# A change to a kernel

A Trainium2 kernel in raw Bass. Each change is traced through the code before it is run; then its result is given, and at the end why.

## The inputs

From the reference program:

~~~python
kernel_name = 'mk_prb_d1_jaxref_r8_664e59'
_drawn_inputs = setup_inputs
def setup_inputs(seed: int=0):
    np.random.seed(seed)
    _w = jnp.asarray
    def _L0_attn_setup():
        import jax, jax.numpy as jnp
        import numpy as np
        ALPHA = 0.99
        EMBED_DIM = 128
        SEQ_LEN = 256
        BATCH = 4
        key = jax.random.key(seed)
        k1, k2, k3 = jax.random.split(key, 3)
        x = jax.random.normal(k1, (BATCH, SEQ_LEN, EMBED_DIM), dtype=jnp.float32)
        scale = 1.0 / np.sqrt(EMBED_DIM)
        W_qkv = jax.random.uniform(k2, (3 * EMBED_DIM, EMBED_DIM), dtype=jnp.float32, minval=-scale, maxval=scale)
        b_qkv = jax.random.uniform(k3, (3 * EMBED_DIM,), dtype=jnp.float32, minval=-scale, maxval=scale)
        return {'x': x, 'W_qkv': W_qkv, 'b_qkv': b_qkv}
    _L0_attn_in = _L0_attn_setup()
    def _L0_ffn_setup():
        import jax, jax.numpy as jnp
        import numpy as np
        B, K, D = (128, 32, 128)
        E = 32
        H = int(D * 0.25)
        def _rsqrt_uniform(key, shape, d):
            bound = d ** (-0.5)
            return jax.random.uniform(key, shape, jnp.float32, -bound, bound)
        key = jax.random.key(seed)
        ks = jax.random.split(key, 7)
        return {'x': jax.random.normal(ks[0], (B, K, D), jnp.float32), 'router_w': _rsqrt_uniform(ks[1], (E, D), D), 'router_b': _rsqrt_uniform(ks[2], (E,), D), 'weights1': _rsqrt_uniform(ks[3], (E, D, H), H), 'bias1': _rsqrt_uniform(ks[4], (E, H), H), 'weights2': _rsqrt_uniform(ks[5], (E, H, D), D), 'bias2': _rsqrt_uniform(ks[6], (E, D), D)}
    _L0_ffn_in = _L0_ffn_setup()
    _d = {'L0_attn_x': _L0_attn_in['x'], 'L0_attn_W_qkv': _L0_attn_in['W_qkv'], 'L0_attn_b_qkv': _L0_attn_in['b_qkv'], 'L0_ffn_router_w': _L0_ffn_in['router_w'], 'L0_ffn_router_b': _L0_ffn_in['router_b'], 'L0_ffn_weights1': _L0_ffn_in['weights1'], 'L0_ffn_bias1': _L0_ffn_in['bias1'], 'L0_ffn_weights2': _L0_ffn_in['weights2'], 'L0_ffn_bias2': _L0_ffn_in['bias2']}
    _x0 = _d['L0_attn_x']
    _d['L0_attn_x'] = jax.random.normal(jax.random.fold_in(jax.random.key(seed), 1), (8, 256, 128), dtype=_x0.dtype)
    del _x0
    return _d
def setup_inputs(seed=0):
    import zlib
    import numpy as np
    out = dict(_drawn_inputs(seed))
    spreads = {}
    factors = {'L0_ffn_bias1': 8.0, 'L0_ffn_bias2': 3.534}
    for name, (base, spread) in spreads.items():
        noise = np.random.default_rng([zlib.crc32(name.encode()), seed]).standard_normal(out[name].shape)
        drawn = base * np.exp(spread * noise) if base else spread * noise
        out[name] = jnp.asarray(drawn.astype(out[name].dtype))
    for name, factor in factors.items():
        out[name] = (out[name] * factor).astype(out[name].dtype)
    return out
~~~

## The kernel

This version passes the check below.

~~~python
from contextlib import ExitStack
import numpy as np
import concourse.bass as bass
from concourse import mybir
F32 = mybir.dt.float32
F32R = mybir.dt.float32r
BF16 = mybir.dt.bfloat16
ALU = mybir.AluOpType
ACT = mybir.ActivationFunctionType
AX = mybir.AxisListType
P = 128
D = 128
SEQ = 256
BATCH = 8
TOK = BATCH * SEQ
GT = 512
NG = TOK // GT
NT = GT // P
NS = GT // SEQ
E = 32
H = 32
EB = P // H
NB = E // EB
VW = D + E + 1
ALPHA = 0.99
EPS = 1e-5
TAIL = 6
LEAD = 4
W1_FIRST = 2 * P
C_ID = 0
C_DESC = C_ID + P
C_EXPERT = C_DESC + E
C_INDEX = C_EXPERT + NB
C_MASK = C_INDEX + 1
C_W = C_MASK + SEQ
A_Q, A_K = 0, D
A_BQ = 2 * D
A_BK = A_BQ + 1
A_V = A_BK + 1
A_R = A_V + D
A_W = A_R + E
def shape_constants():
    c = np.zeros((P, C_W), np.float32)
    j, i = np.arange(P)[:, None], np.arange(SEQ)[None, :]
    decay = np.float32(ALPHA) ** np.maximum(i - j, 0).astype(np.float32)
    c[:, C_MASK:C_W] = np.where(i >= j, decay / np.float32(np.sqrt(D)), 0)
    c[:, C_ID:C_DESC] = np.eye(P)
    c[:, C_DESC:C_EXPERT] = E - np.arange(E)
    c[:, C_EXPERT:C_INDEX] = EB * np.arange(NB)[None, :] + np.arange(P)[:, None] // H
    c[0:E, C_INDEX] = np.arange(E)
    return c
def wait(eng, sem, value):
    if isinstance(value, int) and value <= 0:
        return
    eng.wait_ge(sem, value)
def build(nc, x_d, xT_d, wattn_d, bvr_d, w1_d, w2_d, b1_d, b2_d, const_d, out_d):
    with ExitStack() as ctx:
        def sb(name, shape, dt=F32):
            return ctx.enter_context(nc.sbuf_tensor(name, shape, dt))
        def ps(name, shape=(P, GT), dt=F32):
            return ctx.enter_context(nc.psum_tensor(name, list(shape), dt))
        def sem(name):
            return ctx.enter_context(nc.semaphore(name))
        const = sb("const", [P, C_W])
        ident_bf = sb("ident_bf", [P, P], BF16)
        wattn = sb("wattn", [P, A_W])
        w1 = sb("w1", [P, E * H])
        w1_hi = sb("w1_hi", [P, E * H], F32R)
        w1_lo = sb("w1_lo", [P, E * H], F32R)
        w2 = sb("w2", [P, NB * D])
        w2_hi = sb("w2_hi", [P, NB * D], F32R)
        w2_lo = sb("w2_lo", [P, NB * D], F32R)
        row_w = sb("row_w", [P, VW])
        row_b = sb("row_b", [P, VW])
        g_hi = sb("g_hi", [P, D], F32R)
        g_lo = sb("g_lo", [P, D], F32R)
        u_col = sb("u_col", [P, 1])
        bqk = sb("bqk", [P, 1])
        ones = sb("ones", [P, P])
        minus_half = sb("minus_half", [P, NG * NT])
        warm = sb("warm", [P, 1])
        b1_col = sb("b1_col", [P, NB])
        b2 = sb("b2", [P, D])
        b2_rest = sb("b2_rest", [P, D])
        b2_rest2 = sb("b2_rest2", [P, D])
        b2_parts = sb("b2_parts", [P, D], BF16)
        index_w = sb("index_w", [P, P], BF16)
        x = sb("x", [P, TOK])
        xT_hi = sb("xT_hi", [P, TOK], F32R)
        xT_lo = sb("xT_lo", [P, TOK], F32R)
        route = sb("route", [P, TOK], BF16)
        index = sb("index", [P, TOK], BF16)
        x_byT = sb("x_byT", [P, TOK])
        attT = sb("attT", [P, TOK])
        stats = sb("stats", [P, NG * NT, 6])
        mv = sb("mv", [P, NG * NT, 2])
        var_eps = sb("var_eps", [P, NG * NT])
        rstd = sb("rstd", [P, NG * NT])
        outT = sb("outT", [P, TOK])
        xn = sb("xn", [P, NT, D])
        xT = sb("xT", [P, NT, P])
        v = sb("v", [P, NT, D])
        route_rows = sb("route_rows", [P, NT, E + 1])
        v_hi = sb("v_hi", [P, NS, D], F32R)
        v_lo = sb("v_lo", [P, NS, D], F32R)
        keyT = sb("keyT", [P, NT, P])
        keyT_hi = sb("keyT_hi", [P, NS, P], F32R)
        keyT_lo = sb("keyT_lo", [P, NS, P], F32R)
        top = sb("top", [P, NT])
        is_top = sb("is_top", [P, NT, E])
        rank = sb("rank", [P, NT, E])
        top_rank = sb("top_rank", [P, NT])
        onehot = sb("onehot", [P, NT, 4, E], BF16)
        sc0 = sb("sc0", [P, NS, SEQ])
        sc0_hi = sb("sc0_hi", [P, NS, SEQ], F32R)
        sc0_lo = sb("sc0_lo", [P, NS, SEQ], F32R)
        sc1 = sb("sc1", [P, NS, P])
        RH = NB
        hid = sb("hid", [P, RH, GT])
        routed = sb("routed", [P, RH, GT])
        hid_hi = sb("hid_hi", [P, RH, GT], F32R)
        hid_lo = sb("hid_lo", [P, RH, GT], F32R)
        RP = 2
        ps_hid = [ps(f"ps_hid{i}") for i in range(RP)]
        ps_y = ps("ps_y")
        ps_xk = ps("ps_xk")
        ps_a = ps("ps_a")
        ps_b = ps("ps_b")
        ps_att = ps("ps_att")
        ps_route = ps("ps_route")
        x0_in, x1_in, xrest_in, xT_in, wattn_in, bvr_in, w1_in, w2_in, const_in, b1_in, b2_in, wvr_in, \
            mask_in = [
            sem(n) for n in ("x0_in", "x1_in", "xrest_in", "xT_in", "wattn_in", "bvr_in", "w1_in", "w2_in", "const_in",
                             "b1_in", "b2_in", "wvr_in", "mask_in")]
        b2_split, index_w_ready, half_set = [sem(n) for n in ("b2_split", "index_w_ready", "half_set")]
        ones_ready, warm_ready, bqk_ready, setup_mm, rowb_c = [
            sem(n) for n in ("ones_ready", "warm_ready", "bqk_ready", "setup_mm", "rowb_c")]
        g_hi_ready, g_lo_ready, roww_ready, u_ready, ident_ready = [
            sem(n) for n in ("g_hi_ready", "g_lo_ready", "roww_ready", "u_ready", "ident_ready")]
        w1_hi_ready, w1_first_ready, w1_lo_ready, w2_hi_ready, w2_lo_ready = [
            sem(n) for n in ("w1_hi_ready", "w1_first_ready", "w1_lo_ready", "w2_hi_ready", "w2_lo_ready")]
        stats_step = sem("stats_step")
        eps_ready = sem("eps_ready")
        rstd_ready = sem("rstd_ready")
        xn_ready = sem("xn_ready")
        xT_mm = sem("xT_mm")
        xT_ready = sem("xT_ready")
        xT_hi_ready = sem("xT_hi_ready")
        xT_lo_ready = sem("xT_lo_ready")
        rows_mm = sem("rows_mm")
        route_rows_ready = sem("route_rows_ready")
        v_ready = sem("v_ready")
        v_hi_ready = sem("v_hi_ready")
        v_lo_ready = sem("v_lo_ready")
        key_mm = sem("key_mm")
        key_ready = sem("key_ready")
        key_hi_ready = sem("key_hi_ready")
        key_lo_ready = sem("key_lo_ready")
        argmax_step = sem("argmax_step")
        onehot_ready = sem("onehot_ready")
        route_mm = sem("route_mm")
        route_ready = sem("route_ready")
        index_mm = sem("index_mm")
        index_ready = sem("index_ready")
        sc_mm = sem("sc_mm")
        sc_ready = sem("sc_ready")
        sc_hi_ready = sem("sc_hi_ready")
        sc_lo_ready = sem("sc_lo_ready")
        att_mm = sem("att_mm")
        att_ready = sem("att_ready")
        out_ready = sem("out_ready")
        half_mm = sem("half_mm")
        half_ready = sem("half_ready")
        out_stored = sem("out_stored")
        hid_mm = sem("hid_mm")
        hid_ready = sem("hid_ready")
        routed_ready = sem("routed_ready")
        hid_hi_ready = sem("hid_hi_ready")
        hid_lo_ready = sem("hid_lo_ready")
        tail_lo_ready = sem("tail_lo_ready")
        hid_used = sem("hid_used")
        def cols(t, n):
            return t[:, bass.ts(n, GT)]
        def half(t, h):
            return t[:, (NG - 1) * GT + h * GT // 2:(NG - 1) * GT + (h + 1) * GT // 2]
        def last_y(h):
            return (ps_y, ps_xk)[h][:, 0:GT // 2]
        block = ctx.enter_context(nc.Block())
        @block.sync
        def _(sp):
            sp.dma_start(x[:, 0:GT], x_d[:, 0:GT]).then_inc(x0_in, 16)
            sp.dma_start(const[:, 0:C_MASK], const_d[:, 0:C_MASK]).then_inc(const_in, 16)
            sp.dma_start(w1[:], w1_d).then_inc(w1_in, 16)
            sp.dma_start(x[:, GT:2 * GT], x_d[:, GT:2 * GT]).then_inc(x1_in, 16)
            sp.dma_start(w2[:], w2_d).then_inc(w2_in, 16)
            sp.dma_start(b1_col[:], b1_d).then_inc(b1_in, 16)
            sp.dma_start(b2[:], b2_d).then_inc(b2_in, 16)
            sp.dma_start(const[:, C_MASK:], const_d[:, C_MASK:]).then_inc(mask_in, 16)
            sp.dma_start(x[:, 2 * GT:], x_d[:, 2 * GT:]).then_inc(xrest_in, 16)
            sp.dma_start(x_byT[:], xT_d).then_inc(xT_in, 16)
            with sp.Fori(0, NG - 1) as n:
                sp.wait_ge(out_ready, n + 2)
                sp.dma_start(cols(out_d, n), cols(outT, n)).then_inc(out_stored, 16)
            for h in range(2):
                sp.wait_ge(half_ready, h + 1)
                sp.dma_start(half(out_d, h), half(outT, h)).then_inc(out_stored, 16)
            sp.wait_ge(out_stored, 16 * (NG + 1))
        @block.gpsimd
        def _(pool):
            pool.memset(ones[:], 1.0).then_inc(ones_ready, 1)
            pool.memset(minus_half[:], -0.5).then_inc(half_set, 1)
            pool.dma_start(row_b[:, 0:D + E], bvr_d.partition_broadcast(P)).then_inc(bvr_in, 16)
            def hidden_lo(g, b):
                wait(pool, hid_hi_ready, g * NB + b + 1)
                pool.tensor_tensor(hid_lo[:, b % RH, :], routed[:, b % RH, :], hid_hi[:, b % RH, :].bitcast(F32),
                                   ALU.subtract).then_inc(hid_lo_ready, 1)
            def norm_scale(n):
                tiles = slice(n * NT, (n + 1) * NT)
                pool.wait_ge(eps_ready, n + 1)
                pool.tensor_tensor(rstd[:, tiles], var_eps[:, tiles], minus_half[:, tiles],
                                   ALU.pow).then_inc(rstd_ready, 1)
            def split_values(n):
                wait(pool, v_hi_ready, n + 1)
                wait(pool, att_mm, n)
                pool.tensor_tensor(v_lo[:], v[:, 0:NT:2, :], v_hi[:].bitcast(F32),
                                   ALU.subtract).then_inc(v_lo_ready, 1)
            def split_keys(n):
                wait(pool, key_hi_ready, n + 1)
                wait(pool, sc_mm, n)
                pool.tensor_tensor(keyT_lo[:], keyT[:, 0:NT:2, :], keyT_hi[:].bitcast(F32),
                                   ALU.subtract).then_inc(key_lo_ready, 1)
            def split_scores(n):
                wait(pool, sc_hi_ready, n + 1)
                wait(pool, att_mm, n)
                pool.tensor_tensor(sc0_lo[:], sc0[:], sc0_hi[:].bitcast(F32),
                                   ALU.subtract).then_inc(sc_lo_ready, 1)
            pool.sem_inc(hid_lo_ready, RH)
            pool.wait_ge(half_set, 1)
            norm_scale(0)
            pool.wait_ge(w1_hi_ready, 2)
            pool.tensor_tensor(w1_lo[:, W1_FIRST:], w1[:, W1_FIRST:], w1_hi[:, W1_FIRST:].bitcast(F32),
                               ALU.subtract).then_inc(w1_lo_ready, 1)
            norm_scale(1)
            pool.wait_ge(w2_hi_ready, 1)
            pool.tensor_tensor(w2_lo[:], w2[:], w2_hi[:].bitcast(F32), ALU.subtract).then_inc(w2_lo_ready, 1)
            split_keys(0)
            split_values(0)
            norm_scale(2)
            for b in range(LEAD):
                hidden_lo(0, b)
            norm_scale(3)
            with pool.Fori(0, NG - 1) as g:
                n = g + 1
                split_scores(g)
                hidden_lo(g, 4)
                hidden_lo(g, 5)
                split_values(n)
                split_keys(n)
                hidden_lo(g, 6)
                hidden_lo(g, 7)
                for b in range(LEAD):
                    hidden_lo(n, b)
            split_scores(NG - 1)
            for b in range(LEAD, TAIL):
                hidden_lo(NG - 1, b)
        @block.scalar
        def _(act):
            act.dma_start(wattn[:, 0:A_V], wattn_d[:, 0:A_V]).then_inc(wattn_in, 16)
            act.dma_start(wattn[:, A_V:], wattn_d[:, A_V:]).then_inc(wvr_in, 16)
            def hidden_relu(g, b):
                wait(act, hid_mm, g * NB + b + 1)
                wait(act, routed_ready, g * NB + b + 1)
                act.activation(hid[:, b % RH, :], ps_hid[b % RP][:], ACT.Relu,
                               bias=b1_col[:, b:b + 1]).then_inc(hid_ready, 1)
            def hidden_hi(g, b):
                wait(act, routed_ready, g * NB + b + 1 + RH)
                wait(act, hid_used, g * NB + b + 1)
                act.activation(hid_hi[:, b % RH, :], routed[:, b % RH, :], ACT.Copy).then_inc(hid_hi_ready, 1)
            def evacuate_x(n):
                wait(act, xT_mm, n + 1)
                wait(act, sc_mm, n)
                act.activation(xT[:], ps_xk[:], ACT.Copy).then_inc(xT_ready, 1)
                act.activation(cols(xT_hi, n), ps_xk[:], ACT.Copy).then_inc(xT_hi_ready, 1)
            def value_hi(n):
                wait(act, v_ready, 2 * n + 2)
                wait(act, att_mm, n)
                act.activation(v_hi[:], v[:, 0:NT:2, :], ACT.Copy).then_inc(v_hi_ready, 1)
            def evacuate_keys(n):
                wait(act, key_mm, n + 1)
                wait(act, sc_mm, n)
                wait(act, key_lo_ready, n)
                if isinstance(n, int) and n == 0:
                    act.wait_ge(u_ready, 1)
                act.activation(keyT[:], ps_xk[:], ACT.Identity, bias=u_col[:]).then_inc(key_ready, 1)
                act.activation(keyT_hi[:], ps_xk[:].rearrange("p (t k) -> p t k", t=NT)[:, 0:NT:2, :],
                               ACT.Identity, bias=u_col[:]).then_inc(key_hi_ready, 1)
            def evacuate_route(n):
                wait(act, route_mm, n + 1)
                act.activation(cols(route, n), ps_route[:, 0:GT // 2].bitcast(BF16), ACT.Copy).then_inc(route_ready, 1)
            def evacuate_index(n):
                wait(act, index_mm, n + 1)
                act.activation(cols(index, n), ps_route[:], ACT.Copy).then_inc(index_ready, 1)
            def scores_hi(n):
                wait(act, sc_ready, n + 1)
                wait(act, att_mm, n)
                act.activation(sc0_hi[:], sc0[:], ACT.Copy).then_inc(sc_hi_ready, 1)
            act.wait_ge(ones_ready, 1)
            act.activation(warm[:], ones[:, 0:1], ACT.Relu).then_inc(warm_ready, 1)
            act.sem_inc(hid_ready, RP)
            act.wait_ge(setup_mm, 1)
            act.activation(u_col[:], ps_route[:, D:D + 1], ACT.Copy).then_inc(u_ready, 1)
            act.activation(row_w[:, D + E:VW], ps_route[:, D + 1:D + 2], ACT.Copy).then_inc(roww_ready, 1)
            act.wait_ge(wvr_in, 16)
            act.activation(row_w[:, 0:D + E], wattn[:, A_V:A_W], ACT.Copy).then_inc(roww_ready, 1)
            act.activation(row_b[:, D + E:VW], ps_route[:, D + 2:D + 3], ACT.Copy).then_inc(rowb_c, 1)
            act.activation(g_hi[:], ps_route[:, 0:D], ACT.Copy).then_inc(g_hi_ready, 1)
            act.wait_ge(w1_in, 16)
            act.activation(w1_hi[:, 0:W1_FIRST], w1[:, 0:W1_FIRST], ACT.Copy).then_inc(w1_hi_ready, 1)
            act.activation(w1_hi[:, W1_FIRST:], w1[:, W1_FIRST:], ACT.Copy).then_inc(w1_hi_ready, 1)
            evacuate_x(0)
            act.wait_ge(w2_in, 16)
            act.activation(w2_hi[:], w2[:], ACT.Copy).then_inc(w2_hi_ready, 1)
            evacuate_keys(0)
            act.wait_ge(b1_in, 16)
            hidden_relu(0, 0)
            evacuate_route(0)
            hidden_relu(0, 1)
            evacuate_index(0)
            value_hi(0)
            hidden_relu(0, 2)
            hidden_relu(0, 3)
            for b in range(LEAD):
                hidden_hi(0, b)
            with act.Fori(0, NG - 1) as g:
                n = g + 1
                hidden_relu(g, 4)
                evacuate_x(n)
                hidden_relu(g, 5)
                scores_hi(g)
                hidden_hi(g, 4)
                hidden_hi(g, 5)
                hidden_relu(g, 6)
                value_hi(n)
                evacuate_keys(n)
                evacuate_route(n)
                hidden_hi(g, 6)
                hidden_relu(g, 7)
                hidden_relu(n, 0)
                evacuate_index(n)
                hidden_hi(g, 7)
                hidden_relu(n, 1)
                hidden_hi(n, 0)
                hidden_relu(n, 2)
                hidden_hi(n, 1)
                hidden_relu(n, 3)
                hidden_hi(n, 2)
                hidden_hi(n, 3)
            hidden_relu(NG - 1, 4)
            hidden_relu(NG - 1, 5)
            scores_hi(NG - 1)
            hidden_relu(NG - 1, 6)
            hidden_hi(NG - 1, 4)
            hidden_relu(NG - 1, 7)
            for b in range(5, NB):
                hidden_hi(NG - 1, b)
        @block.vector
        def _(dve):
            def hidden_routed(g, b):
                wait(dve, hid_ready, g * NB + b + 1 + RP)
                wait(dve, hid_lo_ready, g * NB + b + 1)
                dve.scalar_tensor_tensor(routed[:, b % RH, :], cols(index, g),
                                         const[:, C_EXPERT + b:C_EXPERT + b + 1], hid[:, b % RH, :],
                                         ALU.is_equal, ALU.mult).then_inc(routed_ready, 1)
            def tail_lo(b):
                dve.wait_ge(hid_hi_ready, (NG - 1) * NB + b + 1)
                dve.tensor_tensor(hid_lo[:, b % RH, :], routed[:, b % RH, :], hid_hi[:, b % RH, :].bitcast(F32),
                                  ALU.subtract).then_inc(tail_lo_ready, 1)
            def norm_stats(n):
                tiles = range(n * NT, (n + 1) * NT)
                for t in tiles:
                    last = dve.bn_stats(stats[:, t, :], x[:, t * P:(t + 1) * P])
                last.then_inc(stats_step, 1)
                dve.wait_ge(stats_step, 2 * n + 1)
                for t in tiles:
                    last = dve.bn_aggr(mv[:, t, :], stats[:, t, :])
                last.then_inc(stats_step, 1)
                dve.wait_ge(stats_step, 2 * n + 2)
                tiles = slice(tiles.start, tiles.stop)
                dve.tensor_scalar(var_eps[:, tiles], mv[:, tiles, 1], EPS, None, ALU.add).then_inc(eps_ready, 1)
            def norm_apply(n):
                wait(dve, rstd_ready, n + 1)
                wait(dve, xT_mm, n)
                for t in range(NT):
                    dve.tensor_scalar(xn[:, t, :], x[:, bass.ds(n * GT + t * P, P)],
                                      mv[:, bass.ds(n * NT + t, 1), 0],
                                      rstd[:, bass.ds(n * NT + t, 1)], ALU.subtract,
                                      ALU.mult).then_inc(xn_ready, 1)
            def split_x(n):
                wait(dve, xT_hi_ready, n + 1)
                dve.tensor_tensor(cols(xT_lo, n), ps_xk[:], cols(xT_hi, n).bitcast(F32),
                                  ALU.subtract).then_inc(xT_lo_ready, 1)
            def evacuate_route_rows(n):
                wait(dve, rows_mm, n + 1)
                for k, bank in enumerate((ps_a, ps_b)):
                    dve.tensor_tensor(route_rows[:, 2 * k:2 * k + 2, :],
                                      bank[:].rearrange("p (t c) -> p t c", t=2)[:, :, D:VW],
                                      row_b[:, D:VW].unsqueeze(1).broadcast_to([P, 2, E + 1]),
                                      ALU.add).then_inc(route_rows_ready, 1)
            def evacuate_values(n):
                wait(dve, rows_mm, n + 1)
                wait(dve, att_mm, n)
                wait(dve, v_lo_ready, n)
                for k, bank in enumerate((ps_a, ps_b)):
                    dve.tensor_tensor(v[:, 2 * k:2 * k + 2, :],
                                      bank[:].rearrange("p (t c) -> p t c", t=2)[:, :, 0:D],
                                      row_b[:, 0:D].unsqueeze(1).broadcast_to([P, 2, D]),
                                      ALU.add).then_inc(v_ready, 1)
            def rank_top(n):
                logits = route_rows[:, :, 0:E]
                wait(dve, route_rows_ready, 2 * n + 2)
                dve.tensor_reduce(top[:], logits, AX.X, ALU.max).then_inc(argmax_step, 1)
                wait(dve, argmax_step, 5 * n + 1)
                dve.tensor_tensor(is_top[:], logits, top[:].unsqueeze(2).broadcast_to([P, NT, E]),
                                  ALU.is_equal).then_inc(argmax_step, 1)
                wait(dve, argmax_step, 5 * n + 2)
                dve.tensor_tensor(rank[:], is_top[:],
                                  const[:, C_DESC:C_EXPERT].unsqueeze(1).broadcast_to([P, NT, E]),
                                  ALU.mult).then_inc(argmax_step, 1)
            def one_hot(n):
                wait(dve, argmax_step, 5 * n + 3)
                dve.tensor_reduce(top_rank[:], rank[:], AX.X, ALU.max).then_inc(argmax_step, 1)
                wait(dve, argmax_step, 5 * n + 4)
                wait(dve, route_mm, n)
                dve.tensor_tensor(onehot[:, :, 0, :], rank[:], top_rank[:].unsqueeze(2).broadcast_to([P, NT, E]),
                                  ALU.is_equal).then_inc(argmax_step, 1)
                wait(dve, argmax_step, 5 * n + 5)
                dve.tensor_copy(onehot[:, :, 1:4, :], onehot[:, :, 0:1, :].broadcast_to([P, NT, 3, E]))\
                   .then_inc(onehot_ready, 1)
            def mask_scores(n):
                wait(dve, sc_mm, n + 1)
                wait(dve, att_mm, n)
                wait(dve, sc_lo_ready, n)
                for s in range(NS):
                    dve.scalar_tensor_tensor(sc0[:, s, :], ps_a[:, s * SEQ:(s + 1) * SEQ],
                                             route_rows[:, 2 * s, E:], const[:, C_MASK:C_MASK + SEQ],
                                             ALU.add, ALU.mult)
                for s in range(NS):
                    last = dve.scalar_tensor_tensor(sc1[:, s, :], ps_b[:, s * P:(s + 1) * P],
                                                    route_rows[:, 2 * s + 1, E:], const[:, C_MASK:C_MASK + P],
                                                    ALU.add, ALU.mult)
                last.then_inc(sc_ready, 1)
            def add_attention(n):
                wait(dve, att_mm, n + 1)
                dve.tensor_tensor(cols(attT, n), ps_att[:], cols(x_byT, n), ALU.add).then_inc(att_ready, 1)
            def combine_half(h):
                if h == 0:
                    wait(dve, att_ready, NG)
                wait(dve, half_mm, h + 1)
                dve.scalar_tensor_tensor(half(outT, h), last_y(h), 0.0, half(attT, h), ALU.max,
                                         ALU.add).then_inc(half_ready, 1)
            def combine(g):
                wait(dve, att_ready, g + 1)
                wait(dve, hid_used, RH + NB * (g + 1))
                dve.scalar_tensor_tensor(cols(outT, g), ps_y[:], 0.0, cols(attT, g), ALU.max,
                                         ALU.add).then_inc(out_ready, 1)
            dve.sem_inc(routed_ready, RH)
            dve.sem_inc(out_ready, 1)
            dve.wait_ge(x0_in, 16)
            norm_stats(0)
            dve.wait_ge(wattn_in, 16)
            dve.tensor_tensor(bqk[:], wattn[:, A_BQ:A_BK], wattn[:, A_BK:A_V], ALU.mult).then_inc(bqk_ready, 1)
            dve.wait_ge(const_in, 16)
            dve.tensor_copy(ident_bf[:], const[:, C_ID:C_DESC]).then_inc(ident_ready, 1)
            dve.tensor_copy(index_w[:], const[:, C_INDEX:C_MASK].broadcast_to([P, P])).then_inc(index_w_ready, 1)
            norm_apply(0)
            dve.wait_ge(g_hi_ready, 1)
            dve.tensor_tensor(g_lo[:], ps_route[:, 0:D], g_hi[:].bitcast(F32), ALU.subtract).then_inc(g_lo_ready, 1)
            dve.wait_ge(w1_hi_ready, 1)
            dve.tensor_tensor(w1_lo[:, 0:W1_FIRST], w1[:, 0:W1_FIRST], w1_hi[:, 0:W1_FIRST].bitcast(F32),
                              ALU.subtract).then_inc(w1_first_ready, 1)
            dve.wait_ge(x1_in, 16)
            norm_stats(1)
            split_x(0)
            dve.wait_ge(b2_in, 16)
            dve.tensor_copy(b2_parts[:], b2[:]).then_inc(b2_split, 1)
            dve.wait_ge(b2_split, 1)
            dve.tensor_tensor(b2_rest[:], b2[:], b2_parts[:], ALU.subtract).then_inc(b2_split, 1)
            dve.wait_ge(b2_split, 2)
            dve.tensor_copy(b2_parts[2 * E:, :], b2_rest[2 * E:, :]).then_inc(b2_split, 1)
            dve.wait_ge(b2_split, 3)
            dve.tensor_tensor(b2_rest2[3 * E:, :], b2_rest[3 * E:, :], b2_parts[3 * E:, :],
                              ALU.subtract).then_inc(b2_split, 1)
            dve.wait_ge(b2_split, 4)
            dve.tensor_copy(b2_parts[3 * E:, :], b2_rest2[3 * E:, :]).then_inc(b2_split, 1)
            dve.wait_ge(bvr_in, 16)
            dve.wait_ge(rowb_c, 1)
            evacuate_route_rows(0)
            rank_top(0)
            one_hot(0)
            evacuate_values(0)
            dve.wait_ge(xrest_in, 16)
            norm_stats(2)
            dve.wait_ge(index_ready, 1)
            for b in range(LEAD):
                hidden_routed(0, b)
            norm_stats(3)
            dve.wait_ge(mask_in, 16)
            dve.wait_ge(xT_in, 16)
            with dve.Fori(0, NG - 1) as g:
                n = g + 1
                norm_apply(n)
                mask_scores(g)
                hidden_routed(g, 4)
                hidden_routed(g, 5)
                split_x(n)
                evacuate_route_rows(n)
                rank_top(n)
                one_hot(n)
                evacuate_values(n)
                hidden_routed(g, 6)
                add_attention(g)
                hidden_routed(g, 7)
                dve.wait_ge(index_ready, n + 1)
                for b in range(LEAD):
                    hidden_routed(n, b)
                combine(g)
            mask_scores(NG - 1)
            for b in range(LEAD, NB):
                hidden_routed(NG - 1, b)
            tail_lo(6)
            add_attention(NG - 1)
            tail_lo(7)
            combine_half(0)
            combine_half(1)
        @block.tensor
        def _(pe):
            ident = const[:, C_ID:C_DESC]
            def hidden(g, b):
                w = slice(b * P, (b + 1) * P)
                acc = ps_hid[b % RP][:]
                wait(pe, hid_ready, g * NB + b + 1)
                wait(pe, xT_lo_ready, g + 1)
                pe.matmul(acc, w1_hi[:, w], cols(xT_hi, g), start=True, stop=False)
                pe.matmul(acc, w1_hi[:, w], cols(xT_lo, g), start=False, stop=False)
                pe.matmul(acc, w1_lo[:, w], cols(xT_hi, g), start=False, stop=True).then_inc(hid_mm, 1)
            def output(g, b):
                w = slice(b * D, (b + 1) * D)
                if b == 0:
                    wait(pe, out_ready, g + 1)
                    pe.matmul(ps_y[:], b2_parts[:], cols(route, g), start=True, stop=False)
                wait(pe, hid_hi_ready, g * NB + b + 1)
                pe.matmul(ps_y[:], w2_hi[:, w], hid_hi[:, b % RH, :], start=False, stop=False)
                pe.matmul(ps_y[:], w2_lo[:, w], hid_hi[:, b % RH, :], start=False, stop=False)
                wait(pe, hid_lo_ready, g * NB + b + 1 + RH)
                pe.matmul(ps_y[:], w2_hi[:, w], hid_lo[:, b % RH, :], start=False,
                          stop=b == NB - 1).then_inc(hid_used, 1)
            def last_output(b):
                w = slice(b * D, (b + 1) * D)
                halves = [slice(h * GT // 2, (h + 1) * GT // 2) for h in range(2)]
                if b == 0:
                    wait(pe, out_ready, NG)
                    wait(pe, key_hi_ready, NG)
                    for h in range(2):
                        pe.matmul(last_y(h), b2_parts[:], half(route, h), start=True, stop=False)
                wait(pe, hid_hi_ready, (NG - 1) * NB + b + 1)
                if b < NB - 1:
                    for h, half_cols in enumerate(halves):
                        pe.matmul(last_y(h), w2_hi[:, w], hid_hi[:, b, half_cols], start=False, stop=False)
                    for h, half_cols in enumerate(halves):
                        pe.matmul(last_y(h), w2_lo[:, w], hid_hi[:, b, half_cols], start=False, stop=False)
                if b >= TAIL:
                    wait(pe, tail_lo_ready, b - TAIL + 1)
                else:
                    wait(pe, hid_lo_ready, (NG - 1) * NB + b + 1 + RH)
                for h, half_cols in enumerate(halves):
                    if b == NB - 1:
                        pe.matmul(last_y(h), w2_hi[:, w], hid_hi[:, b, half_cols], start=False, stop=False)
                        pe.matmul(last_y(h), w2_lo[:, w], hid_hi[:, b, half_cols], start=False, stop=False)
                    product = pe.matmul(last_y(h), w2_hi[:, w], hid_lo[:, b, half_cols], start=False,
                                        stop=b == NB - 1)
                    if b == NB - 1:
                        product.then_inc(half_mm, 1)
            def transpose_x(n):
                wait(pe, key_hi_ready, n)
                for t in range(NT):
                    wait(pe, xn_ready, NT * n + t + 1)
                    last = pe.transpose(ps_xk[:, t * P:(t + 1) * P], xn[:, t, :], ident)
                last.then_inc(xT_mm, 1)
            def row_products(n):
                wait(pe, xT_ready, n + 1)
                wait(pe, sc_ready, n)
                for t in range(NT):
                    bank = (ps_a, ps_b)[t // 2]
                    last = pe.matmul(bank[:, (t % 2) * SEQ:(t % 2) * SEQ + VW], xT[:, t, :], row_w[:],
                                     start=True, stop=True)
                last.then_inc(rows_mm, 1)
            def key_products(n):
                wait(pe, xT_lo_ready, n + 1)
                wait(pe, xT_ready, n + 1)
                pe.matmul(ps_xk[:], g_hi[:], cols(xT_hi, n), start=True, stop=False)
                pe.matmul(ps_xk[:], g_hi[:], cols(xT_lo, n), start=False, stop=False)
                pe.matmul(ps_xk[:], g_lo[:], cols(xT_hi, n), start=False, stop=True).then_inc(key_mm, 1)
            def transpose_route(n):
                wait(pe, onehot_ready, n + 1)
                wait(pe, index_ready, n)
                for t in range(NT):
                    last = pe.transpose(ps_route[:, t * (P // 2):(t + 1) * (P // 2)].bitcast(BF16),
                                        onehot[:, t].rearrange("p q e -> p (q e)"), ident_bf[:])
                last.then_inc(route_mm, 1)
            def spread_index(n):
                wait(pe, route_ready, n + 1)
                pe.matmul(ps_route[:], index_w[:], cols(route, n), start=True, stop=True).then_inc(index_mm, 1)
            def score_products(n):
                wait(pe, key_lo_ready, n + 1)
                wait(pe, route_rows_ready, 2 * n + 2)
                wait(pe, v_ready, 2 * n + 2)
                for s in range(NS):
                    xs_hi = xT_hi[:, bass.ds(n * GT + s * SEQ, SEQ)]
                    xs_lo = xT_lo[:, bass.ds(n * GT + s * SEQ, SEQ)]
                    acc = ps_a[:, s * SEQ:(s + 1) * SEQ]
                    pe.matmul(acc, keyT_hi[:, s, :], xs_hi, start=True, stop=False)
                    pe.matmul(acc, keyT_hi[:, s, :], xs_lo, start=False, stop=False)
                    pe.matmul(acc, keyT_lo[:, s, :], xs_hi, start=False, stop=True)
                for s in range(NS):
                    last = pe.matmul(ps_b[:, s * P:(s + 1) * P], keyT[:, 2 * s + 1, :], xT[:, 2 * s + 1, :],
                                     start=True, stop=True)
                last.then_inc(sc_mm, 1)
            def attention_products(n):
                wait(pe, sc_lo_ready, n + 1)
                wait(pe, v_lo_ready, n + 1)
                wait(pe, att_ready, n)
                for s in range(NS):
                    acc = ps_att[:, s * SEQ:(s + 1) * SEQ]
                    pe.matmul(acc, v_hi[:, s, :], sc0_hi[:, s, :], start=True, stop=False)
                    pe.matmul(acc, v_hi[:, s, :], sc0_lo[:, s, :], start=False, stop=False)
                    pe.matmul(acc, v_lo[:, s, :], sc0_hi[:, s, :], start=False, stop=False)
                    last = pe.matmul(ps_att[:, s * SEQ + P:(s + 1) * SEQ], v[:, 2 * s + 1, :], sc1[:, s, :],
                                     start=False, stop=True)
                last.then_inc(att_mm, 1)
            pe.wait_ge(wattn_in, 16)
            wq, wk = wattn[:, A_Q:A_K], wattn[:, A_K:A_BQ]
            pe.matmul(ps_route[:, 0:D], wk, wq, start=True, stop=True)
            pe.matmul(ps_route[:, D:D + 1], wq, wattn[:, A_BK:A_V], start=True, stop=True)
            pe.matmul(ps_route[:, D + 1:D + 2], wk, wattn[:, A_BQ:A_BK], start=True, stop=True)
            pe.wait_ge(bqk_ready, 1)
            pe.wait_ge(ones_ready, 1)
            pe.matmul(ps_route[:, D + 2:D + 3], ones[:], bqk[:], start=True, stop=True).then_inc(setup_mm, 1)
            pe.sem_inc(hid_used, RH)
            pe.wait_ge(const_in, 16)
            transpose_x(0)
            pe.wait_ge(roww_ready, 2)
            row_products(0)
            pe.wait_ge(g_lo_ready, 1)
            key_products(0)
            pe.wait_ge(w1_first_ready, 1)
            hidden(0, 0)
            pe.wait_ge(ident_ready, 1)
            transpose_route(0)
            hidden(0, 1)
            pe.wait_ge(index_w_ready, 1)
            spread_index(0)
            pe.wait_ge(w1_lo_ready, 1)
            hidden(0, 2)
            hidden(0, 3)
            score_products(0)
            pe.wait_ge(b2_split, 5)
            pe.wait_ge(w2_lo_ready, 1)
            with pe.Fori(0, NG - 1) as g:
                n = g + 1
                hidden(g, 4)
                output(g, 0)
                transpose_x(n)
                hidden(g, 5)
                output(g, 1)
                row_products(n)
                hidden(g, 6)
                output(g, 2)
                attention_products(g)
                key_products(n)
                hidden(g, 7)
                output(g, 3)
                transpose_route(n)
                hidden(n, 0)
                spread_index(n)
                output(g, 4)
                hidden(n, 1)
                output(g, 5)
                hidden(n, 2)
                output(g, 6)
                hidden(n, 3)
                output(g, 7)
                score_products(n)
            last = NG - 1
            hidden(last, 4)
            hidden(last, 5)
            last_output(0)
            hidden(last, 6)
            last_output(1)
            hidden(last, 7)
            last_output(2)
            last_output(3)
            attention_products(last)
            for b in range(LEAD, NB):
                last_output(b)
def kernel(L0_attn_x, L0_attn_W_qkv, L0_attn_b_qkv, L0_ffn_router_w, L0_ffn_router_b,
           L0_ffn_weights1, L0_ffn_bias1, L0_ffn_weights2, L0_ffn_bias2):
    import concourse.bacc as bacc
    from concourse.bass_utils import run_bass_kernel_spmd
    xs, w, b = np.asarray(L0_attn_x), np.asarray(L0_attn_W_qkv), np.asarray(L0_attn_b_qkv)
    b2 = np.asarray(L0_ffn_bias2)
    wq, wk, wv = w[0:D], w[D:2 * D], w[2 * D:]
    data = {
        "in_x": xs.reshape(TOK // P, P, D).transpose(1, 0, 2).reshape(P, TOK),
        "in_xT": xs.reshape(TOK, D).T,
        "in_wattn": np.concatenate([wq, wk, b[0:D, None], b[D:2 * D, None],
                                    wv.T, np.asarray(L0_ffn_router_w).T], axis=1),
        "in_bvr": np.concatenate([b[2 * D:], np.asarray(L0_ffn_router_b)]),
        "in_w1": np.asarray(L0_ffn_weights1).transpose(1, 0, 2).reshape(D, E * H),
        "in_w2": np.asarray(L0_ffn_weights2).reshape(NB, P, D).transpose(1, 0, 2).reshape(P, NB * D),
        "in_b1": np.asarray(L0_ffn_bias1).reshape(NB, P).T,
        "in_b2": np.concatenate([np.zeros_like(b2), b2, b2, b2]),
        "in_const": shape_constants(),
    }
    data = {k: np.ascontiguousarray(v) for k, v in data.items()}
    nc = bacc.Bacc("TRN2", target_bir_lowering=False, num_devices=1)
    aps = [nc.dram_tensor(k, v.shape, mybir.dt.from_np(v.dtype), kind="ExternalInput").ap()
           for k, v in data.items()]
    out = nc.dram_tensor("outT_d", (P, TOK), F32, kind="ExternalOutput").ap()
    build(nc, *aps, out)
    got = run_bass_kernel_spmd(nc, [data], core_ids=[0]).results[0]["outT_d"]
    return got.T.reshape(BATCH, SEQ, D)
~~~

## The check

Each version is built for the chip and then run in the instruction-level simulator with its race detector on. The run must end, and the outputs must be finite and agree with the reference within bounds. A version can fail by a data race, a semaphore race, a deadlock, NaN or inf, wrong values, a read of memory that it has not written, or a refusal by the build. The simulator fills memory that was never written with NaN and refuses most reads of bytes that still belong to an earlier tile. The race detector takes semaphore waits and drains, with what follows from them, as order. Queue order serves between TensorE's matmuls and transposes, except in the row-tile case below; on another engine it does not order a compute instruction's write after an earlier compute instruction's read, whatever the distance. It also counts as data races, when nothing orders them, two engines on one PSUM bank and 32-partition quadrant, reads included; two matmuls from different row tiles of one tiling mode into one bank and quadrant; and two Pool instructions in which different Q7 cores both read or both write the same 16 partitions, the cores being counted from each operand's start partition. A wait on an engine's compute instruction covers its earlier compute instructions. Most reads of SBUF or PSUM bytes last written under another tensor's name are refused, padding included.

## Change 1, to the kernel above

~~~diff
--- before.py
+++ after.py
@@ -25,6 +25,7 @@
 ALPHA = 0.99
 EPS = 1e-5
 TAIL = 6
+WARM = 8
 LEAD = 4
 W1_FIRST = 2 * P
 C_ID = 0
@@ -193,10 +194,10 @@
             sp.dma_start(w1[:], w1_d).then_inc(w1_in, 16)
             sp.dma_start(x[:, GT:2 * GT], x_d[:, GT:2 * GT]).then_inc(x1_in, 16)
             sp.dma_start(w2[:], w2_d).then_inc(w2_in, 16)
+            sp.dma_start(x[:, 2 * GT:], x_d[:, 2 * GT:]).then_inc(xrest_in, 16)
             sp.dma_start(b1_col[:], b1_d).then_inc(b1_in, 16)
             sp.dma_start(b2[:], b2_d).then_inc(b2_in, 16)
             sp.dma_start(const[:, C_MASK:], const_d[:, C_MASK:]).then_inc(mask_in, 16)
-            sp.dma_start(x[:, 2 * GT:], x_d[:, 2 * GT:]).then_inc(xrest_in, 16)
             sp.dma_start(x_byT[:], xT_d).then_inc(xT_in, 16)
             with sp.Fori(0, NG - 1) as n:
                 sp.wait_ge(out_ready, n + 2)
@@ -244,6 +245,18 @@
             pool.wait_ge(w2_hi_ready, 1)
             pool.tensor_tensor(w2_lo[:], w2[:], w2_hi[:].bitcast(F32), ALU.subtract).then_inc(w2_lo_ready, 1)
             split_keys(0)
+            pool.wait_ge(b2_in, 16)
+            pool.tensor_copy(b2_parts[:], b2[:]).then_inc(b2_split, 1)
+            pool.wait_ge(b2_split, 1)
+            pool.tensor_tensor(b2_rest[:], b2[:], b2_parts[:], ALU.subtract).then_inc(b2_split, 1)
+            pool.wait_ge(b2_split, 2)
+            pool.tensor_copy(b2_parts[2 * E:, :], b2_rest[2 * E:, :]).then_inc(b2_split, 1)
+            pool.wait_ge(b2_split, 3)
+            pool.tensor_tensor(b2_rest2[3 * E:, :], b2_rest[3 * E:, :], b2_parts[3 * E:, :],
+                              ALU.subtract).then_inc(b2_split, 1)
+            pool.wait_ge(b2_split, 4)
+            pool.tensor_copy(b2_parts[3 * E:, :], b2_rest2[3 * E:, :]).then_inc(b2_split, 1)
+            pool.wait_ge(b2_split, 5)
             split_values(0)
             norm_scale(2)
             for b in range(LEAD):
@@ -254,9 +267,9 @@
                 split_scores(g)
                 hidden_lo(g, 4)
                 hidden_lo(g, 5)
-                split_values(n)
                 split_keys(n)
                 hidden_lo(g, 6)
+                split_values(n)
                 hidden_lo(g, 7)
                 for b in range(LEAD):
                     hidden_lo(n, b)
@@ -322,8 +335,8 @@
             act.activation(w2_hi[:], w2[:], ACT.Copy).then_inc(w2_hi_ready, 1)
             evacuate_keys(0)
             act.wait_ge(b1_in, 16)
+            evacuate_route(0)
             hidden_relu(0, 0)
-            evacuate_route(0)
             hidden_relu(0, 1)
             evacuate_index(0)
             value_hi(0)
@@ -340,13 +353,13 @@
                 hidden_hi(g, 4)
                 hidden_hi(g, 5)
                 hidden_relu(g, 6)
-                value_hi(n)
                 evacuate_keys(n)
+                hidden_relu(g, 7)
                 evacuate_route(n)
                 hidden_hi(g, 6)
-                hidden_relu(g, 7)
                 hidden_relu(n, 0)
                 evacuate_index(n)
+                value_hi(n)
                 hidden_hi(g, 7)
                 hidden_relu(n, 1)
                 hidden_hi(n, 0)
@@ -481,29 +494,18 @@
             dve.wait_ge(x1_in, 16)
             norm_stats(1)
             split_x(0)
-            dve.wait_ge(b2_in, 16)
-            dve.tensor_copy(b2_parts[:], b2[:]).then_inc(b2_split, 1)
-            dve.wait_ge(b2_split, 1)
-            dve.tensor_tensor(b2_rest[:], b2[:], b2_parts[:], ALU.subtract).then_inc(b2_split, 1)
-            dve.wait_ge(b2_split, 2)
-            dve.tensor_copy(b2_parts[2 * E:, :], b2_rest[2 * E:, :]).then_inc(b2_split, 1)
-            dve.wait_ge(b2_split, 3)
-            dve.tensor_tensor(b2_rest2[3 * E:, :], b2_rest[3 * E:, :], b2_parts[3 * E:, :],
-                              ALU.subtract).then_inc(b2_split, 1)
-            dve.wait_ge(b2_split, 4)
-            dve.tensor_copy(b2_parts[3 * E:, :], b2_rest2[3 * E:, :]).then_inc(b2_split, 1)
+            dve.wait_ge(xrest_in, 16)
+            norm_stats(2)
             dve.wait_ge(bvr_in, 16)
             dve.wait_ge(rowb_c, 1)
             evacuate_route_rows(0)
             rank_top(0)
             one_hot(0)
             evacuate_values(0)
-            dve.wait_ge(xrest_in, 16)
-            norm_stats(2)
+            norm_stats(3)
             dve.wait_ge(index_ready, 1)
             for b in range(LEAD):
                 hidden_routed(0, b)
-            norm_stats(3)
             dve.wait_ge(mask_in, 16)
             dve.wait_ge(xT_in, 16)
             with dve.Fori(0, NG - 1) as g:
@@ -521,9 +523,10 @@
                 add_attention(g)
                 hidden_routed(g, 7)
                 dve.wait_ge(index_ready, n + 1)
-                for b in range(LEAD):
+                for b in range(LEAD - 1):
                     hidden_routed(n, b)
                 combine(g)
+                hidden_routed(n, LEAD - 1)
             mask_scores(NG - 1)
             for b in range(LEAD, NB):
                 hidden_routed(NG - 1, b)
@@ -637,13 +640,15 @@
                     last = pe.matmul(ps_att[:, s * SEQ + P:(s + 1) * SEQ], v[:, 2 * s + 1, :], sc1[:, s, :],
                                      start=False, stop=True)
                 last.then_inc(att_mm, 1)
+            pe.wait_ge(ones_ready, 1)
+            for _ in range(WARM):
+                pe.matmul(ps_hid[0][:, 0:P], ones[:], ones[:], start=True, stop=True)
             pe.wait_ge(wattn_in, 16)
             wq, wk = wattn[:, A_Q:A_K], wattn[:, A_K:A_BQ]
             pe.matmul(ps_route[:, 0:D], wk, wq, start=True, stop=True)
             pe.matmul(ps_route[:, D:D + 1], wq, wattn[:, A_BK:A_V], start=True, stop=True)
             pe.matmul(ps_route[:, D + 1:D + 2], wk, wattn[:, A_BQ:A_BK], start=True, stop=True)
             pe.wait_ge(bqk_ready, 1)
-            pe.wait_ge(ones_ready, 1)
             pe.matmul(ps_route[:, D + 2:D + 3], ones[:], bqk[:], start=True, stop=True).then_inc(setup_mm, 1)
             pe.sem_inc(hid_used, RH)
             pe.wait_ge(const_in, 16)
~~~

### Trace

1. Hunks in order.
 - `WARM = 8` is a new constant.
 - SP queue: the `x[:, 2 * GT:]` load moves ahead of b1, b2 and the mask. Semaphore `xrest_in`.
 - Pool prologue: the five-step b2 split arrives after `split_keys(0)`, with a sixth wait. It touches `b2`, `b2_parts`, `b2_rest`, `b2_rest2`, `b2_split`.
 - Pool loop: `split_values(n)` moves between `hidden_lo(g, 6)` and `hidden_lo(g, 7)`.
 - ACT prologue: `evacuate_route(0)` precedes `hidden_relu(0, 0)`.
 - ACT loop: `hidden_relu(g, 7)` moves before `evacuate_route(n)`, and `value_hi(n)` moves after `evacuate_index(n)`.
 - DVE prologue: the b2 split leaves; `norm_stats(2)` and `norm_stats(3)` move earlier.
 - DVE loop: `combine(g)` now precedes `hidden_routed(n, 3)`.
 - PE: eight matmuls into `ps_hid[0][:, 0:P]`; the `ones_ready` wait moves to the front.

2. x load. Each load has its own semaphore and destination columns. The only reader that must see `xrest_in` first is `norm_stats(2)`, and `dve.wait_ge(xrest_in, 16)` moved with it. `norm_stats(3)` and the later `norm_apply` calls come after that wait on the same engine. Closed.

3. b2 split on Pool: does each step see its producer? `pool.wait_ge(b2_in, 16)` precedes the first read of `b2`. Step 2 reads `b2_parts` after `b2_split` 1. Step 3 reads `b2_rest[64:]` and overwrites `b2_parts[64:]`, which step 2 read, after value 2. Step 4 reads both at 96 and up, after value 3. Step 5 reads `b2_rest2[96:]` and writes `b2_parts[96:]` after value 4. All five increments come from Pool, one at a time, so each value has one meaning. PE's `pe.wait_ge(b2_split, 5)` still precedes `output(0, 0)`.

4. Do different Q7 cores collide? The Trainium skill's GPSIMD reference says consecutive Pool instructions are no barrier between cores and that a semaphore wait is needed. Counted from the start partition, step 3 (start 64) puts cores 0-3 on partitions 64-127, where cores 4-7 worked in step 2. Step 4 (start 96) puts cores 0-1 on 96-127, where step 3 had cores 2-3. `split_values(0)`, from partition 0, brings cores 6-7 back to 96-127. The waits at 2 and 3 separate the first two changes, and the added `pool.wait_ge(b2_split, 5)` separates the last. `split_keys(0)` and the `w2_lo` subtraction start at 0 like steps 1 and 2, and the wait at 1 covers them before step 3. No pair is left open.

5. Are these operands legal for Pool? All are SBUF; none is PSUM. Within each instruction, inputs and output share start partition 0, 64 or 96, with 128, 64 or 32 partitions. The subtractions mix fp32 and bf16 inputs as elementwise fp32 work; the copies write bf16. The values match those of the DVE version.

6. Does the removal from DVE lose an order? The removed waits are `b2_in` and `b2_split` 1 to 4. Nothing later on DVE touches those buffers. `norm_stats(2)` waits on `stats_step` 5 and 6, `norm_stats(3)` on 7 and 8; the order 0, 1, 2, 3 stands, and so does that of `eps_ready`. `evacuate_route_rows(0)` keeps `bvr_in`, `rowb_c` and `rows_mm`.

7. Warm matmuls. `ones` is written by Pool, and `pe.wait_ge(ones_ready, 1)` now comes first, so it also covers the later bias product. Shapes are fp32 128x128 by 128x128 into 512 bytes of one bank. Could a reader meet them in the bank? The first reader of `ps_hid[0]` is `hidden_relu(0, 0)`, waiting on `hid_mm` 1 from `hidden(0, 0)`, which is later on PE and begins with `start=True`. PE writes land in issue order, with one full row tile throughout. The junk is overwritten before it is read.

8. ACT prologue. `evacuate_route(0)` needs `route_mm` 1. PE issues `hidden(0, 0)` (needs `hid_ready` 1, and `sem_inc` gave 2) and then `transpose_route(0)`, which needs `onehot_ready` 1 from DVE. DVE needs rows and `rowb_c`, all upstream. `spread_index(0)` needs `route_ready`; `hidden(0, 2)` needs `hid_ready` 3, that is `hidden_relu(0, 0)`, which ACT runs next. No cycle. Pool's b2 block sits after `split_keys(0)`, whose inputs come before any of this.

9. ACT loop, g=0, n=1. `hidden_relu(0, 7)` needs `hid_mm` 8. PE's `hidden(0, 7)` needs `hid_ready` 8, i.e. six relus, already done, and sits behind `attention_products(0)` and `key_products(1)`. Those need `sc_lo_ready` 1, `v_lo_ready` 1 and `xT_lo_ready` 2, none of which needs relu 7. Then `evacuate_route(1)` feeds `spread_index(1)`, whose result feeds `evacuate_index(1)`; PE reaches it before `output(0, 4)`. `value_hi(1)` needs `v_ready` 4 and `att_mm` 1, both upstream. `hidden_hi(0, 7)` follows.

10. Pool loop against that. `hidden_lo(0, 6)` needs `hidden_hi(0, 6)`, ahead of `value_hi(1)` on ACT. `split_values(1)` needs `value_hi(1)`, then `hidden_lo(0, 7)` needs `hidden_hi(0, 7)`, ACT's next. PE's `output(0, 6)` and `output(0, 7)` get their inputs. `attention_products(1)`, which wants `v_lo_ready` 2, is in the next trip.

11. Does the later `value_hi(n)` race on `v` or `v_hi`? DVE's next overwrite of `v` waits on `v_lo_ready`, which follows `v_hi_ready`, so both reads are past. `v_hi` is rewritten only after `att_mm` n, and after `v_ready` 2n+2, behind the DVE wait on `v_lo_ready` n, so Pool's old read is past too. `v_lo` keeps its `att_mm` wait.

12. DVE loop: can `combine(g)` before `hidden_routed(n, 3)` hang? At g=0 it needs `hid_used` 16, i.e. `output(0, 7)`. Ahead of that on PE, `hidden(1, 3)` needs `hid_ready` 12, i.e. ten relus, up to `hidden_relu(1, 1)`. ACT reaches this after `hidden_hi(0, 7)`, which needs `routed_ready` 16, given by `hidden_routed(0, 7)` before `combine`. Nothing there needs `hidden_routed(1, 3)`. Its consumer `hidden_hi(1, 3)` is last in ACT's trip and `hidden_lo(1, 3)` last in Pool's; `output(1, 3)` is in the next trip. The middle trip (g=1) shifts every count by 8. At g=2 the same holds, with `hidden_hi(3, 3)` closing before the tail.

13. Counting order: relus, routed blocks, `hidden_hi` and `hidden_lo` still run in ascending b, so each cumulative value names the same block. `ps_y` stays guarded by `out_ready`; `last_output` still waits on `out_ready` NG and `key_hi_ready` NG before using `ps_y` and `ps_xk`.

14. No fault was found. The riskiest new access is Pool's shifted-start write of `b2_parts[3 * E:, :]` followed by the full-height `split_values(0)`; `pool.wait_ge(b2_split, 5)` closes it. The reordered loops show no cycle. The version is expected to pass.

Verdict before the run: it passes the check (chance of passing: 91 in 100).

### Result

The version passed the check.

## Why change 1 passed

A near version failed with a data race:

~~~text
RaceCondition: Serialization hazard (Pool instruction with Q7 core 0 reading SBUF partitions 96-111 then Pool instruction with Q7 core 6 reading SBUF partitions 96-111): the earlier instruction is Pool instruction #18 and engine Pool is only synchronized with Pool instructions through #17 when the current instruction issues; two Q7 cores both reading, or both writing, the same 16 SBUF partitions at the same time can corrupt data and hang the Pool engine (seen on trn2 hardware). Make the Pool engine wait for the earlier instruction's completion before it issues the current one.
Earlier instruction:
[cut]
~~~

From that version to this one:

~~~diff
--- before.py
+++ after.py
@@ -257,4 +257,5 @@
             pool.wait_ge(b2_split, 4)
             pool.tensor_copy(b2_parts[3 * E:, :], b2_rest2[3 * E:, :]).then_inc(b2_split, 1)
+            pool.wait_ge(b2_split, 5)
             split_values(0)
             norm_scale(2)
~~~

The tightest spot is where the b2 split, moved from VectorE to Pool, hands over to `split_values(0)`. Its last step, `pool.tensor_copy(b2_parts[3 * E:, :], b2_rest2[3 * E:, :])`, starts at partition 96. Counting cores from the operand's start, core 0 takes partitions 96-111. `split_values(0)` starts at partition 0, where core 6 takes 96-111. Its own waits, `v_hi_ready` at 1 and a skipped `att_mm` at 0, say nothing about the copy. The Trainium skill's GPSIMD reference says consecutive Pool instructions are not a barrier between Q7 cores.

`pool.wait_ge(b2_split, 5)` makes Pool wait for the copy. The near version lacks only that line. Its message names core 0, then core 6, both reading 96-111, with Pool synchronized only through the instruction before #18. Those are likely the copy and the subtraction in `split_values(0)`.

The message states the deciding rule: two cores must not both read, or both write, the same 16 partitions at once. Inside the split, `pool.wait_ge(b2_split, 2)` and `pool.wait_ge(b2_split, 3)` guard the changes of start to 64 and 96.

On a chip. No chip run of this version is shown, and a pass in the simulator leaves that open.

The trace in hindsight. The forecast was right. Step 4 decided it: it works out the core shifts at starts 64, 96 and 0, places cores 6-7 on 96-127 in `split_values(0)`, and names the wait at 5, which the near version's message confirms. The recounts hold: ten relus for `hid_ready` 12, six for `hid_ready` 8, and 16 for `hid_used` in `combine(0)`. The pass settles, for the simulator, the doubts over the reordered loops in steps 8 to 12 and over the warm matmuls in step 7.

To carry over. When work moves to Pool with operands starting at partition 64 or 96, recount the Q7 cores for each neighbouring pair of Pool instructions, including the one after the block, and look for a completion wait wherever the start changes.
